# A change to a kernel

A Trainium2 kernel in Tile for eight cores. Each change is traced through the code before it is run; then its result is given, and at the end why.

## The reference

~~~python
import numpy as np
import jax
import jax.numpy as jnp
def _softmax(x, axis=-1):
    return jax.nn.softmax(x, axis=axis)
def _gelu(x):
    return jax.nn.gelu(x, approximate=True)
def _silu(x):
    return jax.nn.silu(x)
def _sigmoid(x):
    return jax.nn.sigmoid(x)
def _layernorm(x, axis=-1, eps=1e-5):
    m = jnp.mean(x, axis=axis, keepdims=True)
    v = jnp.var(x, axis=axis, keepdims=True)
    return (x - m) / jnp.sqrt(v + eps)
def _scatter_add(tgt, idx, src, axis=0):
    return tgt.at[idx].add(src)
def _segment_sum(src, seg, n):
    return jax.ops.segment_sum(src, seg, n)
kernel_name = 'mk_conv_preact_d2_conv_nchw256_49dd4a'
def setup_float32(seed: int = 0):
    np.random.seed(seed)
    _w = jnp.asarray
    def _rec_inputs():
        import jax
        import jax.numpy as jnp
        _gk = jax.random.key(0)
        x = -0.0002023 + 1 * jax.random.normal(jax.random.fold_in(_gk, 1), (8, 256, 56, 56), jnp.float32)
        return x
    x = _rec_inputs()
    def _L0_conv_setup():
        import jax, jax.numpy as jnp
        import numpy as np
        KH, KW = (3, 3)
        PAD = 1
        STRIDE = 1
        IN_CH, OUT_CH = (256, 256)
        SPARSITY = 0.9
        key = jax.random.key(0)
        kx, kw, km = jax.random.split(key, 3)
        x = jax.random.normal(kx, (8, IN_CH, 56, 56), dtype=jnp.float32)
        in_feats = IN_CH * KH * KW
        w_dense = jax.random.normal(kw, (OUT_CH, in_feats), dtype=jnp.float32) * 0.05
        mask = (jax.random.uniform(km, (OUT_CH, in_feats)) > SPARSITY).astype(jnp.float32)
        weight = w_dense * mask
        return {'x': x, 'weight': weight}
    _L0_conv_all = _L0_conv_setup()
    _L0_conv_in = {k: v for k, v in _L0_conv_all.items() if k in ('weight', )}
    del _L0_conv_all
    def _L1_conv_setup():
        import jax, jax.numpy as jnp
        from jax import lax
        import numpy as np
        WS = 4
        DIM = 8
        HEADS = 32
        TOT = 256
        CIN = 256
        COUT = 256
        NS = 1
        BN_EPS = 1e-05
        def _avg_pool5(x):
            s = lax.reduce_window(x, 0.0, lax.add, (1, 1, 5, 5), (1, 1, 1, 1), [(0, 0), (0, 0), (2, 2), (2, 2)])
            return s / 25.0
        key = jax.random.key(0)
        k0, k1, k2 = jax.random.split(key, 3)
        B, H, W = (4, 192, 192)
        x = jax.random.normal(k0, (B, CIN, H, W), jnp.float32)
        qkv_w = jax.random.normal(k1, (3 * TOT, CIN), jnp.float32) * 0.02
        proj_w = jax.random.normal(k2, (COUT, TOT * (1 + NS)), jnp.float32) * 0.02
        bn_gamma = jnp.ones((COUT,), jnp.float32)
        bn_beta = jnp.zeros((COUT,), jnp.float32)
        bn_mean = jnp.zeros((COUT,), jnp.float32)
        bn_var = jnp.ones((COUT,), jnp.float32)
        return {'x': x, 'qkv_w': qkv_w, 'proj_w': proj_w, 'bn_gamma': bn_gamma, 'bn_beta': bn_beta, 'bn_mean': bn_mean, 'bn_var': bn_var}
    _L1_conv_all = _L1_conv_setup()
    _L1_conv_in = {k: v for k, v in _L1_conv_all.items() if k in ('qkv_w', 'proj_w', 'bn_gamma', 'bn_beta', 'bn_mean', 'bn_var', )}
    del _L1_conv_all
    return {
        "x": x,
        "L0_conv_weight": _L0_conv_in["weight"],
        "L1_conv_qkv_w": _L1_conv_in["qkv_w"],
        "L1_conv_proj_w": _L1_conv_in["proj_w"],
        "L1_conv_bn_gamma": _L1_conv_in["bn_gamma"],
        "L1_conv_bn_beta": _L1_conv_in["bn_beta"],
        "L1_conv_bn_mean": _L1_conv_in["bn_mean"],
        "L1_conv_bn_var": _L1_conv_in["bn_var"],
    }
def reference_float32(x, L0_conv_weight, L1_conv_qkv_w, L1_conv_proj_w, L1_conv_bn_gamma, L1_conv_bn_beta, L1_conv_bn_mean, L1_conv_bn_var):
    import jax
    import jax.numpy as jnp
    def _L0_conv_ref(x, weight):
        import jax, jax.numpy as jnp
        import numpy as np
        KH, KW = (3, 3)
        PAD = 1
        STRIDE = 1
        IN_CH, OUT_CH = (256, 256)
        SPARSITY = 0.9
        patches = jax.lax.conv_general_dilated_patches(x, filter_shape=(KH, KW), window_strides=(STRIDE, STRIDE), padding=((PAD, PAD), (PAD, PAD)))
        B, F, Ho, Wo = patches.shape
        out = jnp.einsum('of,bfp->bop', weight, patches.reshape(B, F, Ho * Wo))
        return out.reshape(B, weight.shape[0], Ho, Wo)
    def _L1_conv_ref(x, qkv_w, proj_w, bn_gamma, bn_beta, bn_mean, bn_var):
        import jax, jax.numpy as jnp
        from jax import lax
        import numpy as np
        WS = 4
        DIM = 8
        HEADS = 32
        TOT = 256
        CIN = 256
        COUT = 256
        NS = 1
        BN_EPS = 1e-05
        def _avg_pool5(x):
            s = lax.reduce_window(x, 0.0, lax.add, (1, 1, 5, 5), (1, 1, 1, 1), [(0, 0), (0, 0), (2, 2), (2, 2)])
            return s / 25.0
        B, C, H, W = x.shape
        ws = WS
        Hn, Wn = (H // ws, W // ws)
        xw = x.reshape(B, C, Hn, ws, Wn, ws).transpose(0, 2, 4, 1, 3, 5)
        xw = xw.reshape(-1, C, ws, ws)
        N = xw.shape[0]
        qkv = jnp.einsum('nchw,oc->nohw', xw, qkv_w)
        pooled = _avg_pool5(qkv)
        msq = jnp.concatenate([qkv, pooled], axis=1)
        msq = msq.reshape(N, -1, 3 * DIM, ws * ws).transpose(0, 1, 3, 2)
        q = jax.nn.relu(msq[..., :DIM])
        k = jax.nn.relu(msq[..., DIM:2 * DIM])
        v = msq[..., 2 * DIM:]
        v = jnp.pad(v, ((0, 0), (0, 0), (0, 0), (0, 1)), constant_values=1.0)
        kv = jnp.einsum('ngld,nglm->ngdm', k, v)
        out = jnp.einsum('ngld,ngdm->nglm', q, kv)
        out = out[..., :-1] / (out[..., -1:] + 1e-15)
        out = out.transpose(0, 1, 3, 2).reshape(N, -1, ws, ws)
        Cw = out.shape[1]
        out = out.reshape(B, Hn, Wn, Cw, ws, ws).transpose(0, 3, 1, 4, 2, 5)
        out = out.reshape(B, Cw, H, W)
        y = jnp.einsum('nchw,oc->nohw', out, proj_w)
        inv = bn_gamma / jnp.sqrt(bn_var + BN_EPS)
        y = y * inv[None, :, None, None] + (bn_beta - bn_mean * inv)[None, :, None, None]
        return y
    def _gn(v, G=32, eps=1e-5):
        B_, C_, H_, W_ = v.shape
        g = v.reshape(B_, G, C_ // G, H_, W_)
        m = jnp.mean(g, axis=(2, 3, 4), keepdims=True)
        s = jnp.var(g, axis=(2, 3, 4), keepdims=True)
        return ((g - m) / jnp.sqrt(s + eps)).reshape(v.shape)
    def _ln_c(v, eps=1e-6):
        m = jnp.mean(v, axis=1, keepdims=True)
        s = jnp.var(v, axis=1, keepdims=True)
        return (v - m) / jnp.sqrt(s + eps)
    def _ln_t(v, eps=1e-5):
        m = jnp.mean(v, axis=-1, keepdims=True)
        s = jnp.var(v, axis=-1, keepdims=True)
        return (v - m) / jnp.sqrt(s + eps)
    def _to_tokens(v):
        B_, C_, H_, W_ = v.shape
        return v.reshape(B_, C_, H_ * W_).transpose(0, 2, 1)
    def _from_tokens(t, like):
        B_, C_, H_, W_ = like.shape
        return t.transpose(0, 2, 1).reshape(B_, C_, H_, W_)
    x = x + _L0_conv_ref(_gn(x), L0_conv_weight)
    x = x + _L1_conv_ref(_gn(x), L1_conv_qkv_w, L1_conv_proj_w, L1_conv_bn_gamma, L1_conv_bn_beta, L1_conv_bn_mean, L1_conv_bn_var)
    return x
_drawn_inputs = setup_float32
def setup_float32(seed=0):
    import zlib
    import numpy as np
    out = dict(_drawn_inputs(seed))
    spreads = {'L1_conv_bn_gamma': (1.0, 0.6),
     'L1_conv_bn_beta': (0.0, 0.1),
     'L1_conv_bn_mean': (0.0, 0.1),
     'L1_conv_bn_var': (1.0, 0.6)}
    factors = {}
    for name, (base, spread) in spreads.items():
        noise = np.random.default_rng([zlib.crc32(name.encode()), seed]).standard_normal(out[name].shape)
        drawn = base * np.exp(spread * noise) if base else spread * noise
        out[name] = jnp.asarray(drawn.astype(out[name].dtype))
    for name, factor in factors.items():
        out[name] = (out[name] * factor).astype(out[name].dtype)
    return out
def setup_inputs():
    return {k: jnp.asarray(v).astype(jnp.bfloat16) for k, v in setup_float32(0).items()}
def reference(**inputs):
    out = reference_float32(**{k: v.astype(jnp.float32) for k, v in inputs.items()})
    return jax.tree.map(lambda v: v.astype(jnp.bfloat16), out)
~~~

## The kernel

This version passes the check below.

~~~python
import numpy as np
import ml_dtypes
from concourse import mybir, bass
from concourse.libnrt import PhysicalAddress, logical_to_physical_core_id
import concourse.replica_groups as rg
BF = mybir.dt.bfloat16
F32 = mybir.dt.float32
A = mybir.AluOpType
AF = mybir.ActivationFunctionType
ET = mybir.EngineType
NCORE = 8
TOK = 3136
H = 56
NW = 196
def input_shard_spec():
    return {"x": (("core_a", "core_b", "hbm"), None, None, None)}
def _consts():
    p = np.arange(128)
    win, i, j = p // 16, (p // 4) % 4, p % 4
    same = win[:, None] == win[None, :]
    near = (abs(i[:, None] - i[None, :]) <= 2) & (abs(j[:, None] - j[None, :]) <= 2)
    ident = np.eye(128)
    pool = (same & near) * 0.04
    h4 = (p % 32) // 8
    hm = (h4[:, None] == (np.arange(32) // 8)[None, :]) * 1.0
    h16 = p // 8
    e = np.zeros((128, 2, 32))
    for gg in range(2):
        e[p, gg, gg * 16 + h16] = 1.0
    sel = np.zeros((128, 2, 2, 2, 128))
    for s in range(2):
        for gg in range(2):
            for hf in range(2):
                sel[32 * (2 * s + hf) + 16 * gg + h16, s, gg, hf, p] = 1.0
    ind = (win[:, None] == np.arange(8)[None, :]) * 1.0
    bf = np.concatenate([ident / 2, ident / 2, ident / 2, -ident / 2, ident, pool, hm, e.reshape(128, -1), sel.reshape(128, -1), ind, -ident], 1)
    gmat = (p[:, None] // 8 == p[None, :] // 8) / 8.0
    part = np.concatenate([gmat * (3 / 7), gmat / TOK], 1)
    eps = np.tile(np.array([1e-5, 1e-15]), (128, 1))
    f32 = np.concatenate([gmat, eps, part], 1)
    return bf.astype(ml_dtypes.bfloat16), f32.astype(np.float32)
def kernel(tc, ins, outs):
    nc = tc.nc
    V, S, G, T = nc.vector, nc.scalar, nc.gpsimd, nc.tensor
    PSUM = bass.MemoryType.PSUM
    cb_np, cf_np = _consts()
    cb_d = nc.inline_tensor(cb_np, name="cb")
    cf_d = nc.inline_tensor(cf_np, name="cf")
    zero_d = nc.inline_tensor(np.zeros((1, 4096), ml_dtypes.bfloat16), name="zeros")
    out_v = outs[0].rearrange("b (t p) h w -> p b t (h w)", p=128)
    vfix = float(0.04 / np.float32(ml_dtypes.bfloat16(0.04)))
    CH = 256
    chunks = [(2784, 128, 2816, 2912)] + [(t, CH, t, t + CH) for t in range(0, 2816, CH)] + [(2880, CH, 2912, 3136)]
    nch = len(chunks)
    groups = [(0, 8), (8, 16), (16, 24), (24, 32), (32, 39), (39, 44), (44, 51), (51, 56)]
    send_at = [max(k for k, c in enumerate(chunks) if c[2] < 224 * -(-b // 4) and c[3] > 224 * (a // 4)) for a, b in groups]
    with tc.tile_pool(name="const", bufs=1) as cp, tc.tile_pool(name="xn", bufs=2) as xp:
        rcv = [cp.tile([128, 7, 2, (b - a) * 56], BF, name=f"rcv{k}") for k, (a, b) in enumerate(groups)]
        osb = [cp.tile([128, 2, (b - a) * 56], BF, name=f"osb{k}") for k, (a, b) in enumerate(groups)]
        shared = [t[:] for t in rcv]
        S.add_instruction(mybir.InstLoadActFuncSet(act_func_set_id=6, name=nc.get_next_instruction_name(), engine=ET.Activation, ins=[], outs=[]))
        cb = cp.tile([128, cb_np.shape[1]], BF, name="cbt")
        cf = cp.tile([128, cf_np.shape[1]], F32, name="cft")
        half2, halfpm = cb[:, 0:256], cb[:, 256:512]
        ident, IP = cb[:, 512:640], cb[:, 512:768]
        Pm = cb[:, 640:768]
        hm = cb[:, 768:800]
        Em = cb[:, 800:864].rearrange("p (g m) -> p g m", g=2)
        Sel = cb[:, 864:1888].rearrange("p (s g h m) -> p s g h m", s=2, g=2, h=2)
        ind = cb[:, 1888:1896]
        nident = cb[:, 1896:2024]
        gmat, gpart, gsum = cf[:, 0:128], cf[:, 130:258], cf[:, 258:386]
        eps_gn, eps_den = cf[:, 128:129], cf[:, 129:130]
        qkvT = cp.tile([128, 2, 768], BF, name="qkvT")
        projT = cp.tile([128, 4, 256], BF, name="projT")
        bias = cp.tile([128, 2], F32, name="bias")
        nbias = cp.tile([128, 2], F32, name="nbias")
        x1w = cp.tile([128, 2, TOK], BF, name="x1w")
        vbd = [cp.tile([128, 2, 4, 512], BF, name=f"vbd{i}") for i in range(2)]
        qbd_all = cp.tile([128, 2, 4, 4, CH], BF, name="qbd")
        qbd = [qbd_all[:, i] for i in range(2)]
        flat = [t[:].rearrange("p a b c -> p (a b c)") for t in rcv]
        vin = [flat[h].rearrange("p (j r t) -> p j r t", j=4, r=56) for h in range(2)]
        eo = [flat[2 + h][:, 0:3360].rearrange("p (e r t) -> p e r t", e=2, r=56) for h in range(2)]
        with (
            tc.tile_pool(name="p1", bufs=1) as p1,
            tc.tile_pool(name="ptmp", bufs=3) as ptmp,
            tc.tile_pool(name="ps", bufs=2, space=PSUM) as ps,
            tc.tile_pool(name="pm", bufs=3, space=PSUM) as pmp,
            tc.manual_schedule(engines={ET.PE, ET.Activation, ET.DVE, ET.Pool}),
        ):
            xs = p1.tile([128, 2, TOK], BF, name="xs")
            wsb = qbd_all[:].rearrange("p i c g t -> p (i c g t)")[:, 0:4608].rearrange("p (t f) -> p t f", t=2)
            qsb = p1.tile([128, 6, 256], BF, name="qsb")
            pw = p1.tile([128, 2, 512], BF, name="pw")
            bn = p1.tile([128, 4, 2], BF, name="bn")
            convT = p1.tile([128, 2, 12, 256], BF, name="convT")
            xv = ins["x"][0].rearrange("(t p) h w -> p t (h w)", p=128)
            wv = ins["L0_conv_weight"].rearrange("(t p) f -> p t f", p=128)
            HX = 1792
            nc.sync.dma_start(out=xs[:, 0, 0:HX], in_=xv[:, 0, 0:HX])
            nc.sync.dma_start(out=xs[:, 1, 0:HX], in_=xv[:, 1, 0:HX])
            nc.sync.dma_start(out=cb[:, 0:640], in_=cb_d[:, 0:640])
            nc.sync.dma_start(out=xs[:, 0, HX:], in_=xv[:, 0, HX:])
            nc.sync.dma_start(out=xs[:, 1, HX:], in_=xv[:, 1, HX:])
            nc.sync.dma_start(out=wsb[:, 0, 0:1152], in_=wv[:, 0, 0:1152])
            nc.sync.dma_start(out=cf[:], in_=cf_d[:, :])
            nc.sync.dma_start(out=wsb[:, 0, 1152:], in_=wv[:, 0, 1152:])
            nc.sync.dma_start(out=wsb[:, 1], in_=wv[:, 1])
            for q, nm in enumerate(["gamma", "beta", "mean", "var"]):
                nc.sync.dma_start(out=bn[:, q, :], in_=ins[f"L1_conv_bn_{nm}"].rearrange("(t p) -> p t", p=128))
            nc.sync.dma_start(out=cb[:, 640:], in_=cb_d[:, 640:])
            qv = ins["L1_conv_qkv_w"].rearrange("(g h t d) c -> t g h d c", g=2, h=16, t=3)
            for t in range(3):
                for g in range(2):
                    nc.sync.dma_start(out=qsb[:, t * 2 + g, :], in_=qv[t, g])
            nc.sync.dma_start(out=pw[:], in_=ins["L1_conv_proj_w"].rearrange("(t p) f -> p t f", p=128))
            for h in range(2):
                G.memset(eo[h][:, 0, :, 0:1], 0.0)
                G.memset(eo[h][:, 1, :, 28:29], 0.0)
            def group_sums(*terms, early=False):
                pg = pmp.tile([128, 2, 512], F32, name="pge", tag="m")[:, 0] if early else ps.tile([128, 512], F32, name="pg", tag="s")
                for n, (w, me) in enumerate(terms):
                    T.matmul(pg[:, 0:2], lhsT=w, rhs=me, start=n == 0, stop=n == len(terms) - 1)
                return pg
            def rstd(pg, nm):
                gm = cp.tile([128, 2], F32, name=f"gm{nm}")
                V.tensor_copy(gm[:], pg[:, 0:2])
                nv = cp.tile([128, 1], F32, name=f"nv{nm}")
                V.scalar_tensor_tensor(nv[:], gm[:, 0:1], gm[:, 0:1], gm[:, 1:2], op0=A.mult, op1=A.subtract)
                lv = cp.tile([128, 1], F32, name=f"lv{nm}")
                S.activation(lv[:], nv[:], AF.Ln, bias=eps_gn, scale=-1.0)
                rn = cp.tile([128, 2], F32, name=f"rn{nm}")
                S.activation(rn[:, 0:1], lv[:], AF.Exp, scale=-0.5)
                return gm, rn
            def finish(gm, rn):
                V.scalar_tensor_tensor(rn[:, 1:2], gm[:, 0:1], -1.0, rn[:, 0:1], op0=A.mult, op1=A.mult)
                return rn
            def aggregate(stats, nm):
                mv = cp.tile([128, 2], F32, name=f"mv{nm}")
                V.bn_aggr(mv[:], stats)
                V.scalar_tensor_tensor(mv[:, 1:2], mv[:, 0:1], mv[:, 0:1], mv[:, 1:2], op0=A.mult, op1=A.add)
                return mv
            wtap = wsb.rearrange("p o (c y x) -> p o y x c", y=3, x=3)
            def conv_weights(kh, y, oh, eng=None):
                pt = ps.tile([128, 512], F32, name="pt", tag="s")
                g = [wtap[:, oh, y, x, kh * 128:(kh + 1) * 128] for x in range(3)]
                T.matmul(pt[:, 384:512], lhsT=g[2], rhs=ident, start=True, stop=True)
                T.matmul(pt[:, 0:128], lhsT=g[0], rhs=ident, start=True, stop=True)
                T.matmul(pt[:, 128:384], lhsT=g[0], rhs=half2, start=True, stop=False)
                T.matmul(pt[:, 128:384], lhsT=g[1], rhs=halfpm, start=False, stop=False)
                T.matmul(pt[:, 128:384], lhsT=g[2], rhs=half2, start=False, stop=True)
                dst, src = convT[:, kh, 4 * y:4 * y + 4, oh * 128:(oh + 1) * 128], pt[:].rearrange("p (j o) -> p j o", j=4)
                if eng is V:
                    V.tensor_copy(dst, src)
                else:
                    S.activation(dst, src, AF.Copy)
            def normalise(h, r0, r1, engs, parts=(0, 1)):
                src = xs[:, h, r0 * 56:r1 * 56].rearrange("p (r t e) -> p e r t", t=28, e=2)
                for e in parts:
                    dst = eo[h][:, e, r0:r1, 1 - e:29 - e]
                    if engs[e] is V:
                        V.tensor_scalar(dst, src[:, 1 - e], rn1[h][:, 0:1], rn1[h][:, 1:2], op0=A.mult, op1=A.add)
                    else:
                        S.activation(dst, src[:, 1 - e], AF.Identity, bias=rn1[h][:, 1:2], scale=rn1[h][:, 0:1])
            def transform(h, r0, r1, j, eng):
                ev, od = eo[h][:, 0, r0:r1], eo[h][:, 1, r0:r1]
                a, b, op = (
                    (ev[:, :, 1:29], ev[:, :, 0:28], A.subtract),
                    (od[:, :, 0:28], ev[:, :, 1:29], A.add),
                    (ev[:, :, 1:29], od[:, :, 0:28], A.subtract),
                    (od[:, :, 0:28], od[:, :, 1:29], A.subtract),
                )[j]
                eng.tensor_tensor(vin[h][:, j, r0:r1], a, b, op=op)
            def raw_planes(h):
                od, ev = first_rows(h)
                G.tensor_tensor(vin[h][:, 0, 0:9, 1:28], ev[:, :, 1:28], ev[:, :, 0:27], op=A.subtract)
                G.tensor_tensor(vin[h][:, 3, 0:9, 0:27], od[:, :, 0:27], od[:, :, 1:28], op=A.subtract)
                G.tensor_tensor(j1f[:, h], od, ev, op=A.add)
                G.tensor_tensor(vin[h][:, 2, 0:9], ev, od, op=A.subtract)
            def first_rows(h):
                x4 = xs[:, h, 0:504].rearrange("p (r t e) -> p e r t", t=28, e=2)
                return x4[:, 0], x4[:, 1]
            def scale_plane(h, j, gm, rn):
                od, ev = first_rows(h)
                v = vin[h][:, j, 0:9]
                if j == 1:
                    V.tensor_scalar(v, j1f[:, h], rn[:, 0:1], sh2[:, h:h + 1], op0=A.mult, op1=A.add)
                elif j == 2:
                    V.tensor_scalar(v, v, rn[:, 0:1], None, op0=A.mult)
                else:
                    c, edge, src = (slice(1, 28), slice(0, 1), ev) if j == 0 else (slice(0, 27), slice(27, 28), od)
                    V.tensor_scalar(v[:, :, c], v[:, :, c], rn[:, 0:1], None, op0=A.mult)
                    V.tensor_scalar(v[:, :, edge], src[:, :, edge], gm[:, 0:1], rn[:, 0:1], op0=A.subtract, op1=A.mult)
            def prepare(r0, r1):
                for h in range(2):
                    normalise(h, r0, r1, (S, S))
                    for j in range(4):
                        transform(h, r0, r1, j, V if j < 2 else G)
            st1 = p1.tile([128, 2, 7, 6], F32, name="st1")
            sq = p1.tile([128, 2, 2], F32, name="sq")
            scr = flat[4][:, 0:HX]
            def act_stats(n, a, b):
                S.activation(scr[:, 0:b - a], xs[:, 1, a:b], AF.Copy, accum_out=sq[:, n, 0:1])
                S.activation(scr[:, 0:b - a], xs[:, 1, a:b], AF.Square, accum_out=sq[:, n, 1:2])
            def warm(n, src=xs):
                pw_ = pmp.tile([128, 2, 512], F32, name="pwarm", tag="m")
                for _ in range(n):
                    T.matmul(pw_[:, 0, 0:448], lhsT=src[:, 0, 0:128], rhs=src[:, 0, 0:448], start=True, stop=True)
            j1f = p1.tile([128, 2, 9, 28], F32, name="j1f")
            sh2 = p1.tile([128, 2], F32, name="sh2")
            warm(12)
            raw_planes(0)
            raw_planes(1)
            act_stats(0, 0, 1344)
            act_stats(1, 2688, TOK)
            for k in range(4):
                V.bn_stats(st1[:, 0, k], xs[:, 0, k * 448:(k + 1) * 448])
            V.bn_stats(st1[:, 1, 3], xs[:, 1, 1344:HX])
            for k in range(4, 7):
                V.bn_stats(st1[:, 0, k], xs[:, 0, k * 448:(k + 1) * 448])
            me0 = aggregate(st1[:, 0], "a0")
            G.tensor_tensor(sq[:, 0], sq[:, 0], sq[:, 1], op=A.add)
            conv_weights(0, 1, 0)
            pg0 = group_sums((gmat, me0[:]), early=True)
            conv_weights(0, 0, 0)
            V.bn_stats(st1[:, 1, 4], xs[:, 1, HX:HX + 448])
            V.bn_stats(st1[:, 1, 5], xs[:, 1, HX + 448:2688])
            g0 = rstd(pg0, "a0")
            me1 = aggregate(st1[:, 1, 3:6], "a1")
            conv_weights(0, 2, 0, V)
            pg1 = group_sums((gsum, sq[:, 0]), (gpart, me1[:]), early=True)
            g1 = rstd(pg1, "a1")
            conv_weights(1, 1, 0)
            scale_plane(0, 0, *g0)
            scale_plane(0, 3, *g0)
            rn1 = [finish(*g0)]
            scale_plane(1, 0, *g1)
            scale_plane(1, 3, *g1)
            rn1.append(finish(*g1))
            conv_weights(1, 0, 0)
            conv_weights(1, 2, 0)
            bnf = p1.tile([128, 4, 2], F32, name="bnf")
            V.tensor_copy(bnf[:], bn[:])
            lb = p1.tile([128, 2], F32, name="lb")
            S.activation(lb[:], bnf[:, 3, :], AF.Ln, bias=eps_gn)
            inv = p1.tile([128, 2], F32, name="inv")
            S.activation(inv[:], lb[:], AF.Exp, scale=-0.5)
            for h in range(2):
                V.tensor_scalar(sh2[:, h:h + 1], rn1[h][:, 1:2], 2.0, None, op0=A.mult)
            for j in (1, 2):
                scale_plane(0, j, *g0)
                scale_plane(1, j, *g1)
            V.tensor_tensor(inv[:], inv[:], bnf[:, 0, :], op=A.mult)
            mi = p1.tile([128, 2], F32, name="mi")
            V.tensor_tensor(mi[:], bnf[:, 2, :], inv[:], op=A.mult)
            V.tensor_tensor(bias[:], bnf[:, 1, :], mi[:], op=A.subtract)
            pws = p1.tile([128, 2, 4, 4, 32], BF, name="pws")
            def later_weights(k):
                if k == 1:
                    for t in range(2):
                        V.tensor_scalar(
                            pws[:, t].rearrange("p c g m -> p g c m"),
                            pw[:, t].rearrange("p (g c m) -> p g c m", g=4, c=4),
                            inv[:, t:t + 1], None, op0=A.mult,
                        )
                if k == 7:
                    pt = ps.tile([128, 4, 2, 128], BF, name="ptp", tag="s")
                    for c in range(4):
                        for oh in range(2):
                            T.transpose(pt[:, c, oh], pws[:, oh, c].rearrange("p g m -> p (g m)"), ident)
                    S.activation(projT[:].rearrange("p c o -> p (c o)"), pt[:].rearrange("p c t o -> p (c t o)"), AF.Copy)
                if k in (8, 9):
                    kh = k - 8
                    pt = ps.tile([128, 6, 128], BF, name="ptq", tag="s")
                    for q in range(6):
                        T.transpose(pt[:, q], qsb[:, q, kh * 128:(kh + 1) * 128], ident)
                    S.activation(qkvT[:, kh], pt[:].rearrange("p q o -> p (q o)"), AF.Copy)
            def second_stats(t):
                mv = cp.tile([128, 2], F32, name=f"mvb{t}")
                V.bn_aggr(mv[:], st2[:, t])
                me = cp.tile([128, 2], F32, name=f"meb{t}")
                V.tensor_tensor(me[:, 0:1], mv[:, 0:1], bias[:, t:t + 1], op=A.subtract)
                V.scalar_tensor_tensor(me[:, 1:2], me[:, 0:1], me[:, 0:1], mv[:, 1:2], op0=A.mult, op1=A.add)
                return me
            def finish_biased(gm, rn, t):
                V.tensor_tensor(nbias[:, t:t + 1], bias[:, t:t + 1], gm[:, 0:1], op=A.add)
                V.scalar_tensor_tensor(rn[:, 1:2], nbias[:, t:t + 1], -1.0, rn[:, 0:1], op0=A.mult, op1=A.mult)
                return rn
            st2 = p1.tile([128, 2, 7, 6], F32, name="st2")
            held = []
            def outputs(k, oh, sx, m):
                dst = x1w[:, oh, k * 448:(k + 1) * 448].rearrange("p (s w i j e) -> p s e i w j", s=2, w=14, i=4, e=2)
                for e in range(2):
                    for q in range(2):
                        V.tensor_tensor(
                            dst[:, q, e],
                            sx[:, e, q * 112:(q + 1) * 112].rearrange("p (i w j) -> p i w j", i=4, j=2),
                            m[3 * e][:, q * 112:(q + 1) * 112].rearrange("p (i w j) -> p i w j", i=4, j=2),
                            op=A.subtract,
                        )
                V.bn_stats(st2[:, oh, k], x1w[:, oh, k * 448:(k + 1) * 448])
            for k in range(7):
                if 0 < k < 6:
                    prepare(8 * k + 9, min(8 * k + 17, 56))
                if k == 1:
                    for z in [v[:].rearrange("p b c f -> p (b c f)") for v in vbd] + [q.rearrange("p c g t -> p (c g t)") for q in qbd]:
                        nc.sync.dma_start(out=z, in_=zero_d[0:1, :].broadcast_to([128, 4096]))
                for oh in range(2):
                    pm = pmp.tile([128, 2, 512], F32, name="pm", tag="m")
                    final = k == 6
                    m = [pm[:, j // 2, (j % 2) * 224:(j % 2) * 224 + 224] for j in range(4)]
                    seq = [(kh, y) for kh in range(2) for y in (1, 0, 2)]
                    order = [(j, kh, y) for j in (0, 3, 1, 2) for kh, y in seq]
                    for j, kh, y in order:
                        r0 = 1 if (k == 0 and y == 0) else 0
                        r1 = 7 if (k == 6 and y == 2) else 8
                        first, last = (kh, y) == (0, 1), (kh, y) == (1, 2)
                        T.matmul(
                            m[j].rearrange("p (r t) -> p r t", t=28)[:, r0:r1],
                            lhsT=convT[:, kh, y * 4 + j, oh * 128:(oh + 1) * 128],
                            rhs=vin[kh][:, j, 8 * k + r0 + y - 1:8 * k + r1 + y - 1],
                            start=first, stop=last and (j in (1, 2) or not final),
                        )
                        if last and k == 0 and oh == 0 and j != 2:
                            for kh in range(2):
                                conv_weights(kh, (0, 3, 1).index(j), 1)
                        if last and j in (0, 3) and final:
                            e = 0 if j == 0 else 1
                            T.matmul(
                                m[j].rearrange("p (r t) -> p r t", t=28),
                                lhsT=nident,
                                rhs=xs[:, oh, k * 448:(k + 1) * 448].rearrange("p (r t e) -> p e r t", t=28, e=2)[:, e],
                                start=False, stop=True,
                            )
                    c1 = ptmp.tile([128, 224], F32, name="c1")
                    S.activation(c1[:], m[1], AF.Identity, bias=bias[:, oh:oh + 1])
                    if (k, oh) == (6, 0):
                        outputs(*held.pop(0))
                    sd = ptmp.tile([128, 2, 224], F32, name="sd")
                    V.tensor_tensor(sd[:, 0], c1[:], m[2], op=A.add)
                    V.tensor_tensor(sd[:, 1], c1[:], m[2], op=A.subtract)
                    if not final:
                        sx = ptmp.tile([128, 2, 224], F32, name="sx")
                        G.tensor_tensor(
                            sx[:].rearrange("p e (r t) -> p e r t", t=28), sd[:].rearrange("p e (r t) -> p e r t", t=28),
                            xs[:, oh, k * 448:(k + 1) * 448].rearrange("p (r t e) -> p e r t", t=28, e=2), op=A.add,
                        )
                    else:
                        sx = sd
                    held.append((k, oh, sx, m))
                    if len(held) > 1 or final:
                        outputs(*held.pop(0))
                    if (k, oh) == (6, 0):
                        mes = [second_stats(0)]
                    if k == 0 and oh == 0:
                        prepare(9, 17)
                later_weights(k)
            later_weights(8)
            later_weights(9)
            pgs = [group_sums((gmat, mes[0][:]))]
            later_weights(7)
            warm(5, x1w)
            mes.append(second_stats(1))
            g0 = rstd(pgs[0], "b0")
            pgs.append(group_sums((gmat, mes[1][:])))
            warm(4, x1w)
            g1 = rstd(pgs[1], "b1")
            rn2 = [finish_biased(*g0, 0), finish_biased(*g1, 1)]
            warm(3, x1w)
        with (
            tc.tile_pool(name="p2", bufs=2) as p2,
            tc.tile_pool(name="pbig", bufs=3, space=PSUM) as pb,
            tc.tile_pool(name="psml", bufs=2, space=PSUM) as ps,
            tc.collective(replica_groups=[list(range(NCORE))], shared_outs=shared, sems=len(groups)) as cc,
            tc.manual_schedule(engines={ET.PE, ET.Activation, ET.DVE, ET.Pool, ET.SP}),
        ):
            def big(nm):
                return pb.tile([128, 1024], F32, name=nm, tag="b")
            def small(nm):
                return ps.tile([128, 512], F32, name=nm, tag="s")
            st = [dict() for _ in chunks]
            def warm(n):
                pw_ = big("pwarm")
                for _ in range(n):
                    T.matmul(pw_[:, 0:448], lhsT=x1w[:, 0, 0:128], rhs=x1w[:, 0, 0:448], start=True, stop=True)
            def blocks(i):
                return [(b, min(128, chunks[i][1] - 128 * b)) for b in range((chunks[i][1] + 127) // 128)]
            def norm(i):
                t0, n = chunks[i][:2]
                xn = st[i]["xn"] = xp.tile([128, 2, CH], BF, name="xn")
                for t in range(2):
                    V.tensor_scalar(xn[:, t, 0:n], x1w[:, t, t0:t0 + n], rn2[t][:, 0:1], rn2[t][:, 1:2], op0=A.mult, op1=A.add)
            def qkv(i, b):
                if b >= len(blocks(i)):
                    return
                m = blocks(i)[b][1]
                xn = st[i]["xn"]
                if b == 0:
                    st[i]["raw"] = p2.tile([128, 2, 1024], BF, name="raw")
                pq = big("pqkv")
                for kh in range(2):
                    w = xn[:, kh, b * 128:b * 128 + m]
                    T.matmul(pq[0:m, 0:512], lhsT=w, rhs=qkvT[:, kh, 0:512], start=kh == 0, stop=kh == 1)
                    T.matmul(pq[0:m, 512:768], lhsT=w, rhs=qkvT[:, kh, 512:768], start=kh == 0, stop=kh == 1)
                S.activation(st[i]["raw"][0:m, b, 0:768], pq[0:m, 0:768], AF.Copy)
            def relu_k(i):
                m0, nb = blocks(i)[0][1], len(blocks(i))
                kr = st[i]["kr"] = p2.tile([128, 2, 512], BF, name="kr", bufs=3)
                V.tensor_scalar(kr[0:m0, 0:nb, 0:256], st[i]["raw"][0:m0, 0:nb, 256:512], 0.0, None, op0=A.max)
            def pool_kv(i, b):
                if b >= len(blocks(i)):
                    return
                m = blocks(i)[b][1]
                if b == 0:
                    st[i]["pp"] = big("pp")[:].rearrange("p (b f) -> p b f", b=2)
                T.matmul(st[i]["pp"][0:m, b, :], lhsT=Pm[0:m, 0:m], rhs=st[i]["raw"][0:m, b, 256:768], start=True, stop=True)
            def pooled(i):
                raw, kr, pp = st[i]["raw"], st[i]["kr"], st[i]["pp"]
                nb, m = len(blocks(i)), blocks(i)[0][1]
                S.activation(raw[0:m, 0:nb, 768:1024], pp[0:m, 0:nb, 256:512], AF.Copy, scale=vfix)
                S.activation(kr[0:m, 0:nb, 256:512], pp[0:m, 0:nb, 0:256], AF.Relu)
                for p in range(0, m, 16):
                    eng = nc.gpsimd if i == 0 and p in (16, 80) else nc.sync
                    eng.dma_start(out=vbd[i % 2][p:p + 16, 0:nb, (p // 16) % 4, :], in_=raw[p:p + 16, 0:nb, 512:1024])
            def q_transposed(i, b):
                if b >= len(blocks(i)):
                    return
                m = blocks(i)[b][1]
                if b == 0:
                    st[i]["qT"] = p2.tile([128, 2, 2, CH], BF, name="qT", bufs=3)
                pq = small("pq")[:].rearrange("p (g s t) -> p g s t", g=2, s=2)
                ipv = IP.rearrange("p (s t) -> p s t", s=2)[0:m, :, 0:m]
                for gg in range(2):
                    T.matmul(pq[:, gg, :, 0:m], lhsT=st[i]["raw"][0:m, b, gg * 128:(gg + 1) * 128], rhs=ipv, start=True, stop=True)
                S.activation(st[i]["qT"][:, :, :, b * 128:b * 128 + m].rearrange("p s g t -> p g s t"), pq[:, :, :, 0:m], AF.Relu)
            def z_sums(i):
                n = chunks[i][1]
                bl = blocks(i)
                nw, nb = bl[0][1] // 16, len(bl)
                pz = small("pz")[:, 0:64].rearrange("p (b g w) -> p b g w", b=2, g=4)
                st[i]["zs"] = zs = p2.tile([128, 4, 2, 8], F32, name="zs")
                for b, m in bl:
                    for g in range(4):
                        T.matmul(pz[:, b, g, 0:nw], lhsT=st[i]["kr"][0:m, b, g * 128:(g + 1) * 128], rhs=ind[0:m, 0:nw], start=True, stop=True)
                S.activation(zs[:, :, 0:nb, 0:nw], pz[:, 0:nb, :, 0:nw].rearrange("p b g w -> p g b w"), AF.Copy)
            def q_z(i, b):
                if b >= len(blocks(i)):
                    return
                zs, m = st[i]["zs"], blocks(i)[b][1]
                if b == 0:
                    st[i]["qz"] = p2.tile([128, 4, CH], BF, name="qz")
                w = slice(b * 128, b * 128 + m)
                G.tensor_tensor(
                    st[i]["qz"][:, :, w].rearrange("p g (w t) -> p g w t", t=16),
                    st[i]["qT"][:, :, :, w].rearrange("p s g (w t) -> p (s g) w t", t=16),
                    zs[:, :, b, 0:m // 16].unsqueeze(3).broadcast_to([128, 4, m // 16, 16]),
                    op=A.mult,
                )
            def denominators(i):
                hn = chunks[i][1] // 2
                pd = small("pd")
                for s in range(2):
                    for hf in range(2):
                        j = 2 * s + hf
                        for gg in range(2):
                            T.matmul(pd[32 * j:32 * j + 32, 0:hn], lhsT=Em[:, gg], rhs=st[i]["qz"][:, 2 * s + gg, hf * hn:(hf + 1) * hn], start=gg == 0, stop=gg == 1, tile_position=(0, 32 * j))
                ld = p2.tile([128, CH // 2], F32, name="ld")
                S.activation(ld[:, 0:hn], pd[:, 0:hn], AF.Ln, bias=eps_den)
                rd = st[i]["rd"] = p2.tile([128, CH // 2], BF, name="rd")
                S.activation(rd[:, 0:hn], ld[:, 0:hn], AF.Exp, scale=-1.0)
            def q_over_den(i):
                n = chunks[i][1]
                hn = n // 2
                pr = big("prd")[:].rearrange("p (s g t) -> p s g t", s=2, g=2)
                for s in range(2):
                    for gg in range(2):
                        for hf in range(2):
                            T.matmul(pr[:, s, gg, hf * hn:(hf + 1) * hn], lhsT=Sel[:, s, gg, hf], rhs=st[i]["rd"][:, 0:hn], start=True, stop=True)
                qn = st[i]["qn"] = p2.tile([128, 4, CH], BF, name="qn")
                V.tensor_tensor(qn[:, :, 0:n], st[i]["qT"][:, :, :, 0:n].rearrange("p s g t -> p (s g) t"), pr[:, :, :, 0:n].rearrange("p s g t -> p (s g) t"), op=A.mult)
            def spread_q(i):
                n, qn = chunks[i][1], st[i]["qn"]
                for c in range(4):
                    eng = nc.sync if i == nch - 2 else nc.scalar if i == nch - 1 and c % 2 else nc.gpsimd
                    eng.dma_start(out=qbd[i % 2][32 * c:32 * c + 32, :, c, 0:n], in_=qn[32 * c:32 * c + 32, :, 0:n])
            def k_t_v(i, which=(0, 1)):
                if 0 in which:
                    st[i]["kv"] = p2.tile([128, 2, 32, 32], BF, name="kv", bufs=2)
                kv = st[i]["kv"]
                for b, m in blocks(i):
                    if b not in which:
                        continue
                    nr = m // 64
                    pkv = big("pkv")[:].rearrange("p (r c) -> p r c", r=2)
                    for g in range(4):
                        for r in range(nr):
                            for c in range(4):
                                o = g * 128 + c * 32
                                T.matmul(
                                    pkv[32 * c:32 * c + 32, r, g * 128:(g + 1) * 128].rearrange("p (w m) -> p w m", w=4),
                                    lhsT=st[i]["kr"][64 * r:64 * r + 64, b, o:o + 32],
                                    rhs=vbd[i % 2][64 * r:64 * r + 64, b, :, o:o + 32],
                                    start=True, stop=True, tile_position=(64 * r, 32 * c),
                                )
                    V.tensor_tensor(
                        kv[:, b, 0:16 * nr],
                        pkv[:, 0:nr].rearrange("p r (a m) -> p (r a) m", m=32),
                        hm.unsqueeze(1).broadcast_to([128, 16 * nr, 32]),
                        op=A.mult,
                    )
            def q_kv(i):
                n = chunks[i][1]
                pn = big("pn")
                for w in range(n // 16):
                    b, r, w4 = w // 8, (w // 4) % 2, w % 4
                    for g in range(4):
                        T.matmul(
                            pn[32 * g:32 * g + 32, w * 64:(w + 1) * 64].rearrange("p (c t) -> p c t", c=4),
                            lhsT=st[i]["kv"][:, b, r * 16 + g * 4 + w4, :],
                            rhs=qbd[i % 2][:, g, :, w * 16:(w + 1) * 16],
                            start=True, stop=True, tile_position=(0, 32 * g),
                        )
                att = st[i]["att"] = p2.tile([128, 4, CH], BF, name="att")
                S.activation(
                    att[:, :, 0:n].rearrange("p c (w t) -> p c w t", t=16),
                    pn[:, 0:4 * n].rearrange("p (w c t) -> p c w t", c=4, t=16),
                    AF.Copy,
                )
            def project(i):
                c0, n, ta, tb = chunks[i]
                py = small("py")[:].rearrange("p (o t) -> p o t", o=2)
                for oh in range(2):
                    for c in range(4):
                        T.matmul(py[:, oh, 0:n], lhsT=projT[:, c, oh * 128:(oh + 1) * 128], rhs=st[i]["att"][:, c, 0:n], start=c == 0, stop=c == 3)
                for oh in range(2):
                    for sp in range(ta // 224, -(-tb // 224)):
                        t, te = max(ta, 224 * sp), min(tb, 224 * sp + 224)
                        w = slice((t - 224 * sp) // 16, (te - 224 * sp) // 16)
                        for gi, (a, b) in enumerate(groups):
                            i0, i1 = max(a, 4 * sp), min(b, 4 * sp + 4)
                            if i0 >= i1:
                                continue
                            rows = slice(i0 - 4 * sp, i1 - 4 * sp)
                            V.tensor_tensor(
                                osb[gi][:, oh, (i0 - a) * 56:(i1 - a) * 56].rearrange("p (i w j) -> p w i j", w=14, j=4)[:, w],
                                py[:, oh, t - c0:te - c0].rearrange("p (w i j) -> p w i j", i=4, j=4)[:, :, rows],
                                x1w[:, oh, t:te].rearrange("p (w i j) -> p w i j", i=4, j=4)[:, :, rows],
                                op=A.add,
                            )
            def exchange(snd, rec, eng=nc.gpsimd):
                for arm in tc.SwitchCoreId([ET.Pool] if eng is nc.gpsimd else [ET.Pool, ET.SP], n=128):
                    me = arm.logical % 8
                    base = arm.logical - me
                    pa0 = PhysicalAddress.from_phys(logical_to_physical_core_id(base))
                    if me != 0:
                        if snd is not None:
                            mask = rg.get_dma_mask_from_physical(arm.pa.phys, pa0.phys)
                            cc.remote_dma(rcv[snd][:, me - 1], osb[snd][:], remote_sem=cc.sems[snd], pid=pa0.pnc, routing_id=pa0.rid, dma_engine_mask=mask)
                        continue
                    if snd is not None:
                        a, b = groups[snd]
                        nc.gpsimd.dma_start(out=out_v[:, 0, :, a * 56:b * 56], in_=osb[snd][:])
                    if rec is not None:
                        k, r0, r1 = rec
                        if k == 0 and r0 == 0:
                            cc.wait_entry_barrier(synchronizes=[])
                        if r0 == 0:
                            inc = sum(
                                bin(rg.get_dma_mask_from_physical(logical_to_physical_core_id(base + r), pa0.phys)).count("1")
                                for r in range(1, 8)
                            )
                            cc.wait_inc(cc.sems[k], inc, acquire=[rcv[k][:]])
                        a, b = groups[k]
                        eng.dma_start(
                            out=out_v[:, 1 + r0:1 + r1, :, a * 56:b * 56].rearrange("p r t n -> p (r t) n"),
                            in_=rcv[k][:, r0:r1].rearrange("p r t n -> p (r t) n"),
                        )
            todo = []
            def send_after(j):
                if j in send_at:
                    k = send_at.index(j)
                    exchange(k, None)
                    todo.extend([(k, 0, 4), (k, 4, 7)])
            def write_some():
                for rec in todo[:2]:
                    exchange(None, rec)
                del todo[:2]
            norm(0)
            for i in range(nch + 3):
                now, prev, prev2, prev3 = (j if 0 <= j < nch else None for j in (i, i - 1, i - 2, i - 3))
                if now is not None:
                    qkv(now, 0)
                    if prev3 is not None:
                        q_kv(prev3)
                    qkv(now, 1)
                if i == 0:
                    warm(4)
                if i + 1 < nch:
                    norm(i + 1)
                if now is not None:
                    relu_k(now)
                if now is None and prev is not None:
                    g = send_at.index(prev3)
                    q_kv(prev3)
                    warm(6)
                    denominators(prev)
                    project(prev3)
                    exchange(g, None)
                    q_kv(prev2)
                    q_over_den(prev)
                    spread_q(prev)
                    write_some()
                    project(prev2)
                    exchange(g + 1, None)
                    exchange(None, (g, 0, 7), nc.sync)
                    k_t_v(prev)
                    warm(5)
                    q_kv(prev)
                    exchange(None, (g + 1, 0, 7), nc.sync)
                    warm(3)
                    project(prev)
                    exchange(g + 2, None)
                    exchange(None, (g + 2, 0, 7), nc.sync)
                    break
                if prev is not None:
                    denominators(prev)
                if i in (1, 2):
                    warm(3)
                pool_kv(now, 0)
                if prev3 is not None:
                    project(prev3)
                    send_after(prev3)
                pool_kv(now, 1)
                pooled(now)
                if prev is not None:
                    q_over_den(prev)
                    if now == nch - 1:
                        spread_q(prev)
                    k_t_v(prev, (0,))
                q_transposed(now, 0)
                if prev is not None:
                    k_t_v(prev, (1,))
                q_transposed(now, 1)
                z_sums(now)
                for b in range(2):
                    q_z(now, b)
                if prev is not None and now != nch - 1:
                    spread_q(prev)
                write_some()
~~~

## The check

Each version is built for the chip and then run in the instruction-level simulator with its race detector on. The run must end, and the outputs must be finite and agree with the reference within bounds. A version can fail by a data race, a semaphore race, a deadlock, NaN or inf, wrong values, a read of memory that it has not written, or a refusal by the build. The simulator fills memory that was never written with NaN and refuses most reads of bytes that still belong to an earlier tile. Tile gives a tile its slot at its first write; tiles of one tag take their slots in the order in which the code first writes them, while other ready work may be reordered; a deadlock over slots is found when the kernel is built. The race detector takes semaphore waits and drains, with what follows from them, as order. Queue order serves between TensorE's matmuls and transposes, except in the row-tile case below; on another engine it does not order a compute instruction's write after an earlier compute instruction's read, whatever the distance. It also counts as data races, when nothing orders them, two engines on one PSUM bank and 32-partition quadrant, reads included; two matmuls from different row tiles of one tiling mode into one bank and quadrant; and two Pool instructions in which different Q7 cores both read or both write the same 16 partitions, the cores being counted from each operand's start partition. A wait on an engine's compute instruction covers its earlier compute instructions. Most reads of SBUF or PSUM bytes last written under another tensor's name are refused, padding included.

## Change 1, to the kernel above

~~~diff
--- before.py
+++ after.py
@@ -76,7 +76,7 @@
         bias = cp.tile([128, 2], F32, name="bias")
         nbias = cp.tile([128, 2], F32, name="nbias")
         x1w = cp.tile([128, 2, TOK], BF, name="x1w")
-        vbd = [cp.tile([128, 2, 4, 512], BF, name=f"vbd{i}") for i in range(2)]
+        vbd = [cp.tile([128, 2, 4, 512], BF, name=f"vbd{i}") for i in range(3)]
         qbd_all = cp.tile([128, 2, 4, 4, CH], BF, name="qbd")
         qbd = [qbd_all[:, i] for i in range(2)]
         flat = [t[:].rearrange("p a b c -> p (a b c)") for t in rcv]
@@ -341,14 +341,9 @@
                     V.tensor_tensor(sd[:, 0], c1[:], m[2], op=A.add)
                     V.tensor_tensor(sd[:, 1], c1[:], m[2], op=A.subtract)
                     if not final:
-                        sx = ptmp.tile([128, 2, 224], F32, name="sx")
-                        G.tensor_tensor(
-                            sx[:].rearrange("p e (r t) -> p e r t", t=28), sd[:].rearrange("p e (r t) -> p e r t", t=28),
-                            xs[:, oh, k * 448:(k + 1) * 448].rearrange("p (r t e) -> p e r t", t=28, e=2), op=A.add,
-                        )
-                    else:
-                        sx = sd
-                    held.append((k, oh, sx, m))
+                        sv = sd[:].rearrange("p e (r t) -> p e r t", t=28)
+                        G.tensor_tensor(sv, sv, xs[:, oh, k * 448:(k + 1) * 448].rearrange("p (r t e) -> p e r t", t=28, e=2), op=A.add)
+                    held.append((k, oh, sd, m))
                     if len(held) > 1 or final:
                         outputs(*held.pop(0))
                     if (k, oh) == (6, 0):
@@ -422,7 +417,7 @@
                 S.activation(kr[0:m, 0:nb, 256:512], pp[0:m, 0:nb, 0:256], AF.Relu)
                 for p in range(0, m, 16):
                     eng = nc.gpsimd if i == 0 and p in (16, 80) else nc.sync
-                    eng.dma_start(out=vbd[i % 2][p:p + 16, 0:nb, (p // 16) % 4, :], in_=raw[p:p + 16, 0:nb, 512:1024])
+                    eng.dma_start(out=vbd[i % 3][p:p + 16, 0:nb, (p // 16) % 4, :], in_=raw[p:p + 16, 0:nb, 512:1024])
             def q_transposed(i, b):
                 if b >= len(blocks(i)):
                     return
@@ -500,7 +495,7 @@
                                 T.matmul(
                                     pkv[32 * c:32 * c + 32, r, g * 128:(g + 1) * 128].rearrange("p (w m) -> p w m", w=4),
                                     lhsT=st[i]["kr"][64 * r:64 * r + 64, b, o:o + 32],
-                                    rhs=vbd[i % 2][64 * r:64 * r + 64, b, :, o:o + 32],
+                                    rhs=vbd[i % 3][64 * r:64 * r + 64, b, :, o:o + 32],
                                     start=True, stop=True, tile_position=(64 * r, 32 * c),
                                 )
                     V.tensor_tensor(
@@ -598,8 +593,6 @@
                     warm(4)
                 if i + 1 < nch:
                     norm(i + 1)
-                if now is not None:
-                    relu_k(now)
                 if now is None and prev is not None:
                     g = send_at.index(prev3)
                     q_kv(prev3)
@@ -623,6 +616,9 @@
                     exchange(g + 2, None)
                     exchange(None, (g + 2, 0, 7), nc.sync)
                     break
+                if prev2 is not None:
+                    k_t_v(prev2, (0,))
+                relu_k(now)
                 if prev is not None:
                     denominators(prev)
                 if i in (1, 2):
@@ -637,10 +633,11 @@
                     q_over_den(prev)
                     if now == nch - 1:
                         spread_q(prev)
-                    k_t_v(prev, (0,))
                 q_transposed(now, 0)
-                if prev is not None:
-                    k_t_v(prev, (1,))
+                if prev2 is not None:
+                    k_t_v(prev2, (1,))
+                if now == nch - 1:
+                    k_t_v(prev)
                 q_transposed(now, 1)
                 z_sums(now)
                 for b in range(2):
~~~

### Trace

1. The hunks in order.
 - `vbd` grows from two to three tiles of [128, 2, 4, 512] bf16, 8192 B each.
 - `sx` disappears; Pool adds `xs` into `sd` in place, and `held` carries `sd`.
 - `pooled` writes `vbd[i % 3]`.
 - `k_t_v` reads `vbd[i % 3]`.
 - `relu_k(now)` leaves its early place.
 - It returns after the tail's `break`, behind a new `k_t_v(prev2, (0,))`.
 - `k_t_v(prev, (0,))` is removed, `(1,)` becomes `prev2`, and the last full trip adds `k_t_v(prev)`. Tags touched: `b` in PSUM, `kr`, `kv`, `sd`.

2. Does SBUF still hold it? Bytes per partition, rounded to 32:
 - const: rcv 87808, osb 12544, cb 4064, cf 1568, qkvT 3072, projT 2048, bias and nbias 64, x1w 12544, vbd 24576, qbd 16384, the 22 small statistics tiles 704. Sum 165376. xn adds 2048: 167424.
 - p1: xs 12544, qsb 3072, pw 2048, bn 32, convT 12288, st1 352, sq 32, j1f 2016, sh2/bnf/lb/inv/mi 160, pws 2048, st2 352. Sum 34944. ptmp is 3 × (896 + 1792) = 8064. Phase 1 totals 210432.
 - p2: raw 8192, kr 6144, qT 6144, zs 512, qz 4096, ld 1024, rd 1024/2 × 2 = 1024, qn 4096, kv 8192, att 4096. Sum 43520.

3. Correction to step 2: rd is [128, 128] bf16, 256 B per slot and 512 for two, so p2 is 43008 and phase 2 also totals 210432. The Trainium skill's SBUF page gives 224 KiB less 16 KiB of descriptor scratch, about 208 KiB. That leaves about 2,400 B in each phase. Dropping `sx` (5376 B) is what makes phase 1 fit. Any SBUF use inside `tc.collective` is not printed.

4. Who writes the third `vbd` tile first? The k == 1 loop `for z in [... for v in vbd] + ...` iterates the whole list, so each of the three gets 4096 zeros, exactly 2·4·512. `pooled` then fills slot `(p // 16) % 4` for each 16 partitions, the same places for every chunk, so the off-block zeros survive reuse. Chunk 0 fills only b = 0, and its `blocks` holds only b = 0.

5. Can a `vbd` be overwritten before its reader? There are 13 chunks (1 + 11 + 1). Chunk i is loaded on trip i and read by `k_t_v(i)` on trip i+2; the same tile is loaded again on trip i+3. Middle: chunk 5 goes to tile 2 on trip 5, is read on trip 7, reloaded by chunk 8 on trip 8. Last: chunk 12 uses tile 0, whose previous reader `k_t_v(9)` is on trip 11. Tile makes each DMA wait for those TensorE reads; two tiles would have failed at trip i+2 and three do not.

6. Does in-place `sd` work? `sv, sv, xs` is one Pool elementwise instruction, fp32 onto identical addresses, all in SBUF from partition 0, legal on Pool. Every core reads and writes its own 16 partitions, and `outputs` reads after the Pool write through a tracked dependency.

7. Is the slot reuse of `sd` ordered? Formerly its last reader was Pool; now `outputs` on VectorE reads it and VectorE writes the tile three later, and queue order does not count there. With n counting (k, oh), `sd(n)` reads `c1` from ScalarE, which waits for the matmuls into `pm(n)`. `pm` has three slots, so `pm(n)` waits until the `outputs(n-3)` reads of `m[3 * e]` are done, and those same instructions read `sd(n-3)`. That chain orders the write. `held` lags by one trip, so `outputs(n-3)` is issued before `sd(n)` for n = 3, for a middle n and for 12 and 13; no slot cycle arises.

8. Is each `kv` made before `q_kv`? Trip 2: `k_t_v(0)`, and `q_kv(0)` is on trip 3. Trip 7: `k_t_v(5)`, then `q_kv(5)` on trip 8. Trip 12: `k_t_v(10, (0,))`, `k_t_v(10, (1,))`, then `k_t_v(11)`. Trip 13 (tail): `q_kv(10)`, `q_kv(11)`, `k_t_v(12)`, `q_kv(12)`. Every chunk has one maker; trips 0 and 1 are guarded by `prev2 is not None`. For chunk 0 the `(1,)` call finds its `kv` and skips.

9. Are two `kv` slots enough? On trip 12 `kv(10)` takes the slot of `kv(8)`, read on trip 11, and `kv(11)` that of `kv(9)`, read by `q_kv(9)` near the start of trip 12. `kv(12)` takes that of `kv(10)`, read earlier in the tail. All releases precede the request in program order.

10. Are three `kr` slots enough now that `kr` lives longer? On trip i, `kr(i)` is written while `kr(i-1)` and `kr(i-2)` are alive: three. It needs `kr(i-3)` gone, whose last use is `k_t_v(i-3, (1,))` on trip i-1. On trip 12, `kr(12)` replaces `kr(9)`, finished on trip 11; `kr(10)` and `kr(11)` are read later that trip. Moving `relu_k` keeps it ahead of `pooled` and `z_sums`. In the tail `now` is None but `break` comes first.

11. PSUM tag `b`, three slots of two banks. Middle trip: pqkv, pn, pqkv, pkv, pp, prd, pkv. `pp` is first written after the new pkv and its evacuation by `pooled` precedes prd in order. Trip 12 adds two pkv after `k_t_v(10, (1,))`. Each slot's reader on VectorE or ScalarE is issued earlier than the request. Can VectorE and TensorE block each other? VectorE issues norm, kv multiply, relu; the multiply needs TensorE work whose inputs (`kr(i-2)`, `vbd`) come from earlier trips and whose slot is freed by earlier ScalarE or VectorE reads. No cycle.

12. Bank conflicts of the moved matmuls: row tile r of `k_t_v` writes `pkv[..., r, ...]`, a separate bank, and c picks the quadrant. On trip 2 pkv reuses a slot of tag `b` (trip 0: pqkv, warm, pp; trip 1: pqkv, pqkv, warm, pp, prd), likely that of pp or prd, evacuated by ScalarE or VectorE, so a wait stands between. The tail's order is untouched.

13. Remaining places: `qbd`, `qT`, `raw`, the exchange, its semaphores and Pool's order are not altered; `spread_q` on trip 12 still follows `q_kv(9)`.

14. Weighing: no fault is found. The riskiest new access is the VectorE write of `sd` over its earlier VectorE read, closed by the `pm` rotation in step 7. The residual doubt is the margin of about 2,400 B of step 3, since the collective's own needs are unseen. The forecast is that the build fits and the run agrees with the reference.

Verdict before the run: it passes the check (chance of passing: 85 in 100).

### Result

The version passed the check.

## Why change 1 passed

A near version gave wrong values:

~~~text
AssertionError: relative error 4.112099e-02 > 2e-2
assert 0.0411209937904228 < 0.02
~~~

From that version to this one:

~~~diff
--- before.py
+++ after.py
@@ -77,5 +77,5 @@
         nbias = cp.tile([128, 2], F32, name="nbias")
         x1w = cp.tile([128, 2, TOK], BF, name="x1w")
-        vbd = [cp.tile([128, 2, 4, 512], BF, name=f"vbd{i}") for i in range(2)]
+        vbd = [cp.tile([128, 2, 4, 512], BF, name=f"vbd{i}") for i in range(3)]
         qbd_all = cp.tile([128, 2, 4, 4, CH], BF, name="qbd")
         qbd = [qbd_all[:, i] for i in range(2)]
@@ -342,12 +342,7 @@
                     V.tensor_tensor(sd[:, 1], c1[:], m[2], op=A.subtract)
                     if not final:
-                        sx = ptmp.tile([128, 2, 224], F32, name="sx")
-                        G.tensor_tensor(
-                            sx[:].rearrange("p e (r t) -> p e r t", t=28), sd[:].rearrange("p e (r t) -> p e r t", t=28),
-                            xs[:, oh, k * 448:(k + 1) * 448].rearrange("p (r t e) -> p e r t", t=28, e=2), op=A.add,
-                        )
-                    else:
-                        sx = sd
-                    held.append((k, oh, sx, m))
+                        sv = sd[:].rearrange("p e (r t) -> p e r t", t=28)
+                        G.tensor_tensor(sv, sv, xs[:, oh, k * 448:(k + 1) * 448].rearrange("p (r t e) -> p e r t", t=28, e=2), op=A.add)
+                    held.append((k, oh, sd, m))
                     if len(held) > 1 or final:
                         outputs(*held.pop(0))
@@ -423,5 +418,5 @@
                 for p in range(0, m, 16):
                     eng = nc.gpsimd if i == 0 and p in (16, 80) else nc.sync
-                    eng.dma_start(out=vbd[i % 2][p:p + 16, 0:nb, (p // 16) % 4, :], in_=raw[p:p + 16, 0:nb, 512:1024])
+                    eng.dma_start(out=vbd[i % 3][p:p + 16, 0:nb, (p // 16) % 4, :], in_=raw[p:p + 16, 0:nb, 512:1024])
             def q_transposed(i, b):
                 if b >= len(blocks(i)):
@@ -501,5 +496,5 @@
                                     pkv[32 * c:32 * c + 32, r, g * 128:(g + 1) * 128].rearrange("p (w m) -> p w m", w=4),
                                     lhsT=st[i]["kr"][64 * r:64 * r + 64, b, o:o + 32],
-                                    rhs=vbd[i % 2][64 * r:64 * r + 64, b, :, o:o + 32],
+                                    rhs=vbd[i % 3][64 * r:64 * r + 64, b, :, o:o + 32],
                                     start=True, stop=True, tile_position=(64 * r, 32 * c),
                                 )
~~~

The easiest thing to break was `vbd` reuse. After the change, `k_t_v(prev2, (1,))` comes after `pooled(now)` in the same trip, so three chunks need their own tile between load and last read. `vbd[i % 3]` in `pooled` and in `k_t_v` provides this: chunk 3 goes to tile 0 while chunk 1, still to be read, lies in tile 1. The tile is reloaded only at trip i+3, and Tile orders that DMA behind the TensorE reads of trip i+2.

The near version keeps the delayed reads but indexes with `i % 2` over two tiles. On trip 3, `pooled(3)` rewrites `vbd[1]` before `k_t_v(1, (1,))` is issued, so block 1 of chunk 1 multiplies its own `kr` by chunk 3's v. This recurs for block 1 of chunks 1 to 10. Chunk 0 has no block 1; chunks 11 and 12 are read before any reload. Block 0 is read ahead of `pooled`. Every access is ordered as coded, so the fault is finite wrong data: `relative error 4.112099e-02 > 2e-2`. The message names no buffer. Of the lines that differ, the `sx`/`sd` ones compute the same sums, and the original kernel passes with `sx`, so only the `vbd` lines can change the values.

The original kernel read `vbd` one trip after loading, so two tiles sufficed there. The deciding rule is Tile's: it orders dependent accesses as written and does not restore overwritten values.

On a chip. No chip run of this version is shown, and a pass in the simulator leaves that open.

The trace in hindsight. The forecast was right. Step 5 decided it: reload at trip i+3, last read at trip i+2, and "two tiles would have failed at trip i+2", which the near version's run bears out.

Step 2 is false in "rd 1024/2 × 2 = 1024" and "Sum 43520": `rd` takes 256 B per slot, 512 B for two, and the sum is 43008. Step 3 already corrects both. The other totals recount, including 210432 B per phase and about 2,400 B spare.

Step 5 is too general in "read by `k_t_v(i)` on trip i+2": chunks 11 and 12 are read one trip after loading, on trips 12 and 13, as step 8 lists. Neither is reloaded, so the conclusion stands.

Step 3's open doubt about the collective's own SBUF needs is settled as far as the build goes: it fits. Step 14 names the `sd` rewrite as the riskiest access, although the near version shows the `vbd` depth as the place that broke; step 5 had closed that.

To carry over. When a change delays the reads of a hand-rotated buffer by a trip, compare, in code order, the last read of each part with the next write to the same index. Tile keeps the written order of dependent accesses, so a rotation one buffer short gives ordered but wrong data.
